# A change to a kernel

A Trainium2 kernel in raw Bass for eight cores. Each change is traced through the code before it is run; then its result is given, and at the end why.

## The inputs

From the reference program:

~~~python
kernel_name = 'mk_seq_preln_d1_jaxref_1024_4d04ab'
def setup_inputs(seed: int = 0):
    np.random.seed(seed)
    _w = jnp.asarray
    def _L0_attn_setup():
        import jax, jax.numpy as jnp
        import numpy as np
        B, S, D = (2, 2048, 1024)
        H = 16
        DH = D // H
        key = jax.random.key(seed)
        k1, k2, k3, k4 = jax.random.split(key, 4)
        scale = 0.02
        x = jax.random.normal(k1, (B, S, D), dtype=jnp.float32)
        W_query = jax.random.normal(k2, (D, D), dtype=jnp.float32) * scale
        W_key = jax.random.normal(k3, (D, D), dtype=jnp.float32) * scale
        W_value = jax.random.normal(k4, (D, D), dtype=jnp.float32) * scale
        return {'x': x, 'W_query': W_query, 'W_key': W_key, 'W_value': W_value}
    _L0_attn_in = _L0_attn_setup()
    def _L0_ffn_setup():
        import jax, jax.numpy as jnp
        import numpy as np
        B, S, D_MODEL, D_HIDDEN = (4, 2048, 1024, 4096)
        def act_quant(x):
            scale = 127.0 / jnp.clip(jnp.max(jnp.abs(x), axis=-1, keepdims=True), 1e-05)
            return jnp.clip(jnp.round(x * scale), -128, 127) / scale
        def weight_quant(w):
            scale = 1.0 / jnp.clip(jnp.mean(jnp.abs(w)), 1e-05)
            return jnp.clip(jnp.round(w * scale), -1, 1) / scale
        def bit_linear(x, w):
            xq = x + jax.lax.stop_gradient(act_quant(x) - x)
            wq = w + jax.lax.stop_gradient(weight_quant(w) - w)
            return jnp.einsum('bsd,hd->bsh', xq, wq)
        def depthwise_conv1d(x_bcl, w, b):
            y = jax.lax.conv_general_dilated(x_bcl, w, window_strides=(1,), padding=[(1, 1)], dimension_numbers=('NCH', 'OIH', 'NCH'), feature_group_count=x_bcl.shape[1])
            return y + b[None, :, None]
        key = jax.random.key(seed)
        ks = jax.random.split(key, 5)
        lim1 = 1.0 / np.sqrt(D_MODEL)
        lim2 = 1.0 / np.sqrt(D_HIDDEN)
        limc = 1.0 / np.sqrt(3.0)
        return {'x': jax.random.normal(ks[0], (B, S, D_MODEL), dtype=jnp.float32), 'w1': jax.random.uniform(ks[1], (D_HIDDEN, D_MODEL), jnp.float32, -lim1, lim1), 'conv_w': jax.random.uniform(ks[2], (D_HIDDEN, 1, 3), jnp.float32, -limc, limc), 'conv_b': jax.random.uniform(ks[3], (D_HIDDEN,), jnp.float32, -limc, limc), 'w2': jax.random.uniform(ks[4], (D_MODEL, D_HIDDEN), jnp.float32, -lim2, lim2)}
    _L0_ffn_in = _L0_ffn_setup()
    _d = {
        "L0_attn_x": _L0_attn_in["x"],
        "L0_attn_W_query": _L0_attn_in["W_query"],
        "L0_attn_W_key": _L0_attn_in["W_key"],
        "L0_attn_W_value": _L0_attn_in["W_value"],
        "L0_ffn_w1": _L0_ffn_in["w1"],
        "L0_ffn_conv_w": _L0_ffn_in["conv_w"],
        "L0_ffn_conv_b": _L0_ffn_in["conv_b"],
        "L0_ffn_w2": _L0_ffn_in["w2"],
    }
    _x0 = _d["L0_attn_x"]
    _d["L0_attn_x"] = jax.random.normal(jax.random.fold_in(jax.random.key(seed), 1), (8, 2048, 1024), dtype=_x0.dtype)
    del _x0
    return _d
~~~

## The kernel

This version passes the check below. Parts that the changes do not touch are left out, as marked.

~~~python
from contextlib import ExitStack
import numpy as np
import concourse.bass as bass
import concourse.mybir as mybir
from concourse.bass_utils import run_bass_kernel_spmd
F32 = mybir.dt.float32
BF16 = mybir.dt.bfloat16
F16 = mybir.dt.float16
F8 = mybir.dt.float8e4
I16 = mybir.dt.int16
AF = mybir.ActivationFunctionType
ALU = mybir.AluOpType
AX = mybir.AxisListType
S = 2048
D = 1024
H = 16
DH = 64
HID = 4096
NCORES = 8
NT = S // 128
GRP = 256
NGRP = S // GRP
VW = DH + 1
QD = 4 * GRP
HR = 12
NP = 8
RP = 8
PM = 3
def unit(t, kind, kc=None):
    at = {"full": ((0, kc, 512),), "a": ((0, 4 * t, 512),),
          "b": ((0, 4 * t + 1, 384), (384, 4 * t + 3, 128)),
          "c": ((256, 4 * t + 2, 256),)}[kind]
    return kind, at
def units_of(t):
    if t == 0:
        return [unit(t, k) for k in "abc"]
    full = [unit(t, "full", kc) for kc in range(4 * t)]
    place = {1: 4, 2: 6, 3: 4}[t]
    seq = full[:1] + [unit(t, "a"), unit(t, "b")] + full[1:]
    return seq[:place] + [unit(t, "c")] + seq[place:]
UNITS = [(t, i) + u for t in range(4) for i, u in enumerate(units_of(t))]
UN = len(UNITS)
NU = NP * UN
FIRST = [n for n, (t, i, kind, at) in enumerate(UNITS) if i == 0]
LAST = FIRST[1:] + [UN]
def unit_of(u):
    hp, s = divmod(u, UN)
    return (hp,) + UNITS[s]
def masked_before(u):
    hp, s = divmod(u, UN)
    return 12 * hp + sum(kind != "full" for t, i, kind, at in UNITS[:s])
def value_slot(u):
    hp, t, i, kind, at = unit_of(u)
    if t == 1:
        return u - i + 6 + i // 2
    return u - i + 5 + i // 2 if i < 4 else u + 3
def units_valued_in(slot):
    return [u for u in range(max(0, slot - 6), min(NU, slot - 2))
            if value_slot(u) == slot]
def build_program():
    nc = bass.Bass("TRN2", target_bir_lowering=False)
    x_h = nc.dram_tensor("x", [S, D], F32, kind="ExternalInput").ap()
    wqk_h = nc.dram_tensor("wqk", [NP, 2, 128, D], F32, kind="ExternalInput").ap()
    wv_h = nc.dram_tensor("wv", [D, D], F32, kind="ExternalInput").ap()
    w1q_h = nc.dram_tensor("w1q", [8, 128, HID], F32, kind="ExternalInput").ap()
    w2p_h = nc.dram_tensor("w2p", [128, 32 * D], F32, kind="ExternalInput").ap()
    convw_h = nc.dram_tensor("convw", [128, 96], F32, kind="ExternalInput").ap()
    convb_h = nc.dram_tensor("convb", [128, 32], F32, kind="ExternalInput").ap()
    idbf_h = nc.dram_tensor("idbf", [128, 128], BF16, kind="ExternalInput").ap()
    idf_h = nc.dram_tensor("idf", [128, 128], F32, kind="ExternalInput").ap()
    mask_h = nc.dram_tensor("mask", [128, 128], BF16, kind="ExternalInput").ap()
    negm_h = nc.dram_tensor("negm", [128, 128], BF16, kind="ExternalInput").ap()
    part32_h = nc.dram_tensor("part32", [128, 128], BF16, kind="ExternalInput").ap()
    onesf_h = nc.dram_tensor("onesf", [128, 128], F32, kind="ExternalInput").ap()
    out_h = nc.dram_tensor("out", [S, D], F32, kind="ExternalOutput").ap()
    x1scr = nc.dram_tensor("x1scr", [S, D], F32, kind="Internal").ap()
    t1scr = nc.dram_tensor("t1scr", [8, 128, HID], F8, kind="Internal").ap()
    t2scr = nc.dram_tensor("t2scr", [128, 32 * D], F8, kind="Internal").ap()
    es = ExitStack()
    with es:
        def sem(name):
            return es.enter_context(nc.semaphore(name))
        def sb(name, shape, dt, at=es):
            return at.enter_context(nc.sbuf_tensor(name, shape, dt))
        def ps(name, shape, dt, at=es):
            return at.enter_context(nc.psum_tensor(name, shape, dt))
# ... lines 87 to 122 left out
        v_epi = sem("v_epi")
        g_x1 = sem("g_x1")
# ... lines 125 to 143 left out
        a_tB = sem("a_tB")
        v_tap = sem("v_tap")
# ... lines 146 to 157 left out
        v_own = sem("v_own")
# ... lines 159 to 201 left out
        PT = sb("PT", [128, RP * 1024], BF16, esA2)
        ctx = sb("ctx", [128, 2 * 512], F32, esA2)
        psS = [ps(f"psS{i}", [128, 1024], F32, esA2) for i in range(2)]
        psPV = ps("psPV", [128, 1024], F32, esA2)
# ... lines 206 to 229 left out
        psM = [ps(f"psM{i}", [128, 512], F32, esB) for i in range(4)]
        psO = [ps(f"psO{i}", [128, 512], F32, esB) for i in range(2)]
        esB.close()
        block = es.enter_context(nc.Block())
        BEFORE = {7: 0, 9: 2, 12: 5, 14: 7}
        ASIDE = {8: 1, 10: 3, 11: 4, 13: 6, 15: 8}
        NASIDE = len(ASIDE)
        HALVES = []
# ... lines 238 to 240 left out
        HALVES = HALVES[:110]
        NSTEP = 64
        MAGIC = 12582912.0
        def wbuf_slot(n):
            return wbuf[:, (n % 2) * 2048:(n % 2 + 1) * 2048]
        def wbuf_landed(e, n):
            e.wait_ge(d_wb[n % 2], 16 * (n // 2 + 1))
        def stepped(e, k):
            if k in ASIDE.values():
                e.wait_ge(a_ws, sum(n <= k for n in ASIDE.values()))
            else:
                e.wait_ge(v_ws, k + 1 - sum(n < k for n in ASIDE.values()))
        def wv_quarter(n):
            return wvst[:, 2 * n * D:2 * (n + 1) * D]
        def t8s_slot(i):
            return t8s[:, (i % 2) * 2048:(i % 2 + 1) * 2048]
        def x1_tile(st):
            return x1[:, D * st:D * (st + 1)]
        def q_chunk(c):
            return (qkE, qkO)[c // 4 % 2][:, 512 * (c % 4):512 * (c % 4 + 1)]
        def k_chunk(c):
            at = S + 512 * (c % 4)
            return (qkE, qkO)[c // 4 % 2][:, at:at + 512]
        def pt_unit(u):
            return PT[:, (u % RP) * 1024:(u % RP + 1) * 1024]
        def batch(i):
            return [0, 1, 2] if i == 0 else [
                st for st in (2 * i + 1, 2 * i + 2) if st < NT]
        def tokens(e, st):
            if st < 5:
                e.wait_ge(g_x1, 4 * (NP - 1) + st // 4 + 1)
                return x1_tile(st)
            e.wait_ge(d_x1t[st % 4], 16 * ((st - 5) // 4 + 1))
            return x1t[:, (st % 4) * D:(st % 4 + 1) * D]
        def lcol(i, k, n):
            at = 48 * (i % 2) + 3 * k
            return lnc[:, at:at + n]
        def pcol(i, k, n):
            if i < 2:
                return lcol(i, k, n)
            at = 384 + 48 * (i % 2) + 3 * k
            return psD[:, at:at + n]
        def hs_quad(q):
            return hs[:, (q % HR) * QD:(q % HR + 1) * QD]
        def tb_quad(q):
            return tb[:, (q % 2) * QD:(q % 2 + 1) * QD]
        def hq_of(g):
            return (hqa, hqb)[g % 2]
        SCALED = {2: (0, 1), 3: (2,), 4: (3, 4), 5: (5,), 6: (6,), 7: (7,)}
        ROUNDED = {3: (0, 1), 4: (2,), 5: (3, 4), 6: (5,), 7: (6,)}
        TAKEN = (1, 3)
        MAXED = (1, 2)
        LASTQ = 8 * (NGRP - 1)
        def value_bank(n):
            return (psV[0], psV[1], psV[2], psK, psQK, psN)[n] if n < 6 \
                else psV[n % 3]
        def attention_over(e):
            e.wait_ge(t_pv, NU)
            e.wait_ge(a_exp, NU)
            e.wait_ge(v_ws, NSTEP - NASIDE)
            e.wait_ge(v_fin, 4)
            e.wait_ge(d_wo[0], 16 * 16)
            e.wait_ge(d_wo[1], 16 * 16)
        def x1_spilled(e):
            for t in range(4):
                e.wait_ge(d_x1s[t], 16)
        @block.sync
        def _(e):
            def load_x(st):
                e.dma_start(out=x1_tile(st), in_=x_h[128 * st:128 * (st + 1), :]
                            ).then_inc(d_x[st], 16)
            def load_wv(n):
                e.dma_start(
                    out=wv_quarter(n).rearrange("p (c d) -> p c d", d=D),
                    in_=wv_h[256 * n:256 * (n + 1), :]
                    .rearrange("(c p) d -> p c d", p=128)
                ).then_inc(d_wv[n], 16)
            def load_w(k):
                if k >= 2:
                    stepped(e, k - 2)
                i = k % 16
                if k // 16 in (1, 3):
                    src = w2p_h[:, 2048 * i:2048 * (i + 1)]
                else:
                    src = w1q_h[i // 2, :, 2048 * (i % 2):2048 * (i % 2 + 1)]
                e.dma_start(out=wbuf_slot(k), in_=src).then_inc(d_wb[k % 2], 16)
# ... lines 327 to 337 left out
            def store_t(i):
                stepped(e, 32 + i)
                if i < 16:
                    dst = t1scr[i // 2, :, 2048 * (i % 2):2048 * (i % 2 + 1)]
                else:
                    dst = t2scr[:, 2048 * (i - 16):2048 * (i - 15)]
                e.dma_start(out=dst, in_=t8s_slot(i)).then_inc(d_wo[i % 2], 16)
            def load_w1(q):
                if q >= 3:
                    e.wait_ge(t_mm1, 4 * (q - 2))
                e.dma_start(
                    out=w1b[:, (q % 3) * 4096:(q % 3 + 1) * 4096],
                    in_=t1scr[q % 8]
                ).then_inc(d_w1[q % 3], 16)
# ... lines 352 to 368 left out
            attention_over(e)
            def load_x1t(st):
                if st >= 9:
                    e.wait_ge(a_xqf, st - 6)
                e.dma_start(out=x1t[:, (st % 4) * D:(st % 4 + 1) * D],
                            in_=x1scr[128 * st:128 * (st + 1), :]
                            ).then_inc(d_x1t[st % 4], 16)
            def load_x1g(u):
                if u >= 2:
                    e.wait_ge(d_out[u % 2], 16 * (u // 2))
                e.dma_start(out=x1g[:, (u % 2) * D:(u % 2 + 1) * D],
                            in_=x1scr[128 * u:128 * (u + 1), :]
                            ).then_inc(d_x1g[u % 2], 16)
            def store_out(u):
                e.wait_ge(v_epi2, 2 * (u + 1))
                e.dma_start(out=out_h[128 * u:128 * (u + 1), :],
                            in_=x1g[:, (u % 2) * D:(u % 2 + 1) * D]
                            ).then_inc(d_out[u % 2], 16)
            for G in range(NGRP + 2):
                for b in range(8):
                    q = 8 * G + b + 2
                    if 3 <= q < 8 * NGRP:
                        load_w1(q)
                    if b == 1 and G >= 3:
                        store_out(2 * (G - 3) + 1)
                    if b == 2 and 3 <= G <= 9:
                        load_x1g(2 * (G - 3) + 3)
                    if b == 5 and G >= 2:
                        store_out(2 * (G - 2))
                    if b == 6 and 2 <= G <= 8:
                        load_x1g(2 * (G - 2) + 2)
                    if b in (5, 6) and 9 <= 2 * G + b + 2 < NT:
                        load_x1t(2 * G + b + 2)
                    if G == 0 and b == 2:
                        e.wait_ge(d_x1s[1], 16)
                        e.wait_ge(d_x1s[2], 16)
                        load_x1t(5)
                        load_x1t(6)
                    if G == 0 and b in (6, 7):
                        load_x1t(b + 1)
                    if G == 1 and b in (4, 5):
                        load_x1g(b - 4)
                    if 8 * G + b in (4, 6, 8, 10):
                        x1_spilled(e)
                        e.wait_ge(a_xqf, 2)
                        q4 = 4 * G + b // 2 - 2
                        e.dma_start(
                            out=w2T[:, 8 * q4 * D:8 * (q4 + 1) * D],
                            in_=t2scr[:, 8 * q4 * D:8 * (q4 + 1) * D]
                        ).then_inc(d_w2, 16)
            store_out(2 * NGRP - 1)
            e.wait_ge(d_out[0], 16 * NGRP)
            e.wait_ge(d_out[1], 16 * NGRP)
        @block.gpsimd
        def _(e):
            def load_wqk(hp, w):
                if 2 * hp + w >= 1:
                    e.wait_ge(g_wqk, 2 * hp + w)
                e.dma_start(out=wqkst[:], in_=wqk_h[hp, w]).then_inc(d_wqk, 16)
            def cast_wqk(hp, w):
                if hp >= 2:
                    e.wait_ge(t_qk, 8 * (hp - 1))
                e.wait_ge(d_wqk, 16 * (2 * hp + w + 1))
                at = ((hp % 2) * 2 + w) * D
                e.tensor_copy(wqkb[:, at:at + 512], wqkst[:, 0:512])
                e.tensor_copy(wqkb[:, at + 512:at + 1024],
                              wqkst[:, 512:1024]).then_inc(g_wqk, 1)
            def square(c, w):
                if c >= 2:
                    e.wait_ge(t_nrm, 2 * (c - 2) + w + 1)
                at = 1024 * w + 512 * (c % 2)
                if w == 0:
                    e.wait_ge(v_q, c + 1)
                    src = q_chunk(c)
                else:
                    e.wait_ge(a_k, c + 1)
                    src = k_chunk(c)
                e.tensor_tensor(sqb[:, at:at + 512], src, src,
                                ALU.mult).then_inc(g_sq, 1)
            own = 0
            def norm_product(c):
# ... lines 450 to 456 left out
                if t == 0:
                    e.tensor_tensor(prod, low, qn[:, at:at + 1], ALU.mult
                                    ).then_inc(g_prod, 1)
                else:
                    before = (kn if t == 1 else kmin)[:, at - 1:at]
                    e.wait_ge(g_own, own)
# ... lines 463 to 467 left out
            def place_bias(d):
                e.wait_ge(a_c, d + 1)
                if d >= 4:
                    e.wait_ge(a_exp, UN * (d // 2 - 2) + LAST[2 * (d % 2) + 1])
                at = 2 * (d % 4)
                e.tensor_scalar(nbias[:, at:at + 2], smalls[:, 26:28], -4.0,
                                -80.0, ALU.mult, ALU.max).then_inc(g_bias, 1)
            def mask_unit(u):
                hp, t, i, kind, at = unit_of(u)
                e.wait_ge(a_exp, u + 1)
                sl = pt_unit(u).rearrange("p (h w) -> p h w", w=512)
                for n, (x0, kc, width) in enumerate(at):
                    part = sl[:, :, x0:x0 + 128]
                    inst = e.tensor_tensor(
                        part, part,
                        maskt[:].unsqueeze(1).to_broadcast([128, 2, 128]),
                        ALU.mult)
                inst.then_inc(g_mask, 1)
            def add_ctx(hp, t):
                it = 4 * hp + t
                e.wait_ge(v_epi, it + 1)
                xsl = x1[:, 4 * t * D:(4 * t + 4) * D].rearrange(
                    "p (m d) -> p m d", d=D)
                for m in range(4):
                    xm = xsl[:, m, 128 * hp:128 * (hp + 1)]
                    inst = e.tensor_tensor(
                        xm, xm, ctx[:, 512 * (it % 2) + 128 * m:
                                    512 * (it % 2) + 128 * (m + 1)], ALU.add)
                inst.then_inc(g_x1, 1)
            def spill_x1(t):
                e.wait_ge(g_x1, 4 * (NP - 1) + t + 1)
                e.dma_start(
                    out=x1scr[512 * t:512 * (t + 1), :]
                    .rearrange("(m p) d -> p m d", p=128),
                    in_=x1[:, 4 * t * D:(4 * t + 4) * D].rearrange(
                        "p (m d) -> p m d", d=D)).then_inc(d_x1s[t], 16)
            def round_first(st):
                e.wait_ge(v_lnc, 1)
                e.wait_ge(g_x1, 4 * (NP - 1) + 1)
                e.wait_ge(t_sc, UN * (NP - 1))
                e.wait_ge(t_nrm, 8 * NP)
                if st >= 1:
                    e.wait_ge(g_xqs, st)
                e.tensor_scalar(xqf[:, (st % 2) * D:(st % 2 + 1) * D],
                                x1_tile(st), lcol(0, 8, 3)[:, st:st + 1],
                                lcol(0, 9, 3)[:, st:st + 1],
                                ALU.mult, ALU.add).then_inc(g_xqf, 1)
# ... lines 515 to 528 left out
            def place_guards():
                e.wait_ge(t_qk, 8 * NP)
                ap = xqT[:].rearrange("p (c s) -> p c s", s=S + 2)
                e.memset(ap[:, :, 0:1], 0.0)
                e.memset(ap[:, :, S + 1:S + 2], 0.0).then_inc(g_guard, 1)
            def cast_wv(n):
                e.wait_ge(d_wv[n], 16)
                if n == 0:
                    e.tensor_copy(Wvb[:, 0:D], wvst[:, 0:D])
                at = (2 * n + 1) * D
                e.tensor_copy(Wvb[:, at:at + D],
                              wvst[:, at:at + D]).then_inc(g_wv, 1)
# ... lines 541 to 610 left out
            def add_taps(q):
                for j in range(4):
                    part = slice(GRP * j, GRP * (j + 1))
                    e.wait_ge(v_tap, 4 * q + j + 1)
                    e.wait_ge(a_tB, 4 * q + j + 1)
                    e.tensor_tensor(hs_quad(q)[:, part], hs_quad(q)[:, part],
                                    tb_quad(q)[:, part],
                                    ALU.add).then_inc(g_add, 1)
            def scale_h(q):
                at = (q // 8 % 2) * GRP
                e.wait_ge(a_srow, q // 8 + 1)
                for j in range(4):
                    part = hs_quad(q)[:, GRP * j:GRP * (j + 1)]
                    inst = e.tensor_tensor(part, part, srow[:, at:at + GRP],
                                           ALU.mult)
                inst.then_inc(g_mul, 1)
# ... lines 627 to 642 left out
        def _(e):
            def turn_ln(st):
                e.wait_ge(a_ln, st + 1)
                if st >= 2:
                    e.wait_ge(v_lnT, st - 1)
                for c in range(8):
                    at = (st % 2) * D + 128 * c
                    inst = e.transpose(psTr[st % 2][:, 128 * c:128 * (c + 1)],
                                       lnst[:, at:at + 128], idbf[:])
                inst.then_inc(t_lntr, 1)
            def value_part(st, nh, part, parts):
                each = 8 // parts
                n = 2 * st + nh
# ... lines 656 to 669 left out
            def values(st):
                e.wait_ge(v_lnT, st + 1)
                value_part(st, 0, 0, 1)
                if st == 3:
                    turn_ln(4)
                value_part(st, 1, 0, 1)
            def values_quarter(n, sts):
                e.wait_ge(g_wv, n + 1)
                if 1 <= n <= 2:
                    e.wait_ge(a_wv, n)
                if n == 3:
                    e.wait_ge(v_wv, 1)
                for st in sts:
                    e.wait_ge(v_lnT, st + 1)
                    value_part(st, 0, n, 4)
                    value_part(st, 1, n, 4)
            def project(c, w, part, parts, bank):
                hp = c // 4
                if part == 0:
# ... lines 689 to 706 left out
            def norms(c, w):
# ... lines 708 to 714 left out
                if (c, w) in ((11, 0), (19, 0)):
                    e.wait_ge(v_fin, 2 if c == 11 else 4)
                bank = psQK if c >= 4 and w == 0 else psN
                at = 1024 * w + 512 * (c % 2)
                e.matmul(bank[:], part32[:], sqb[:, at:at + 512], start=True,
                         stop=True).then_inc(t_nrm, 1)
            def weight_sum(f):
                e.wait_ge(v_q, 12 if f == 0 else 20)
                e.wait_ge(v_fin, 2 * f + 1)
                e.matmul(psQK[:, 0:1], onesf[:], smalls[:, 30:31],
                         start=True, stop=True).then_inc(t_fin, 1)
# ... lines 726 to 750 left out
            def context(u):
                hp, t, i, kind, at = unit_of(u)
                if i == 0 and 4 * hp + t >= 1:
                    e.wait_ge(v_epi, 4 * hp + t)
                if kind != "full" and hp < PM:
                    e.wait_ge(g_mask, masked_before(u) + 1)
# ... lines 757 to 771 left out
            def filler(s):
                if s == 0:
                    e.wait_ge(v_nrm, 8 * NP - 1)
                if s == 9:
                    e.wait_ge(v_nrm, 8 * NP)
                e.matmul((psQK, psN)[s >= 9][:], idbf[:], vaug[:, 0:512],
                         start=True, stop=True, skip_group_check=True)
# ... lines 779 to 851 left out
                    if k == 7:
                        norms(c, 0)
                if hp == NP - 1:
                    filler(s)
                    if s in (29, 32, 35):
                        transpose_xq((s - 29) // 3)
            e.wait_ge(a_exp, NU)
            def first(q):
                e.wait_ge(d_w1[q % 3], 16 * (q // 3 + 1))
                if q % 8 == 0:
                    e.wait_ge(v_xqT, 3)
                    if q >= 8:
                        e.wait_ge(a_xqT, min(2 * (q // 8), NT - 3))
                for j in range(4):
                    n = 4 * q + j
                    if n >= 4:
                        e.wait_ge(a_tB, n - 3)
                        e.wait_ge(v_tap, n - 3)
                    for kc in range(8):
                        at = (q % 3) * 4096 + 512 * kc + 128 * j
                        x0 = (S + 2) * kc + GRP * (q // 8)
                        inst = e.matmul(psM[j][:, 0:GRP + 2],
                                        w1b[:, at:at + 128],
                                        xqT[:, x0:x0 + GRP + 2],
                                        start=(kc == 0), stop=(kc == 7))
                    inst.then_inc(t_mm1, 1)
            def second(g, b):
                m, n, half = b // 4, (b // 2) % 2, b % 2
                o = 4 * g + 2 * m + n
                if half == 0:
                    e.wait_ge(v_hq, 8 * g + 4)
                    if o >= 2:
                        e.wait_ge(v_epi2, o - 1)
                else:
                    e.wait_ge(v_hq, 8 * g + 8)
                for kc in range(16 * half, 16 * half + 16):
                    at = GRP * kc + 128 * m
                    inst = e.matmul(psO[n][:], hq_of(g)[:, at:at + 128],
                                    w2T[:, D * kc + 512 * n:
                                        D * kc + 512 * (n + 1)],
# ... lines 892 to 894 left out
            def turn_max(g):
                at = (g % 2) * GRP
                e.wait_ge(v_max, 8 * (g + 1))
                if g >= 1:
                    e.wait_ge(a_srow, g)
                e.wait_ge(a_xqT, min(2 * g + 2, NT - 3))
                e.transpose(psNb[:, 0:128], amf[:, at:at + 128], idf[:])
                e.transpose(psNb[:, 128:256], amf[:, at + 128:at + 256],
                            idf[:]).then_inc(t_amx, 1)
            def spread_scale(g):
                e.wait_ge(v_dg, g + 1)
                e.matmul(psNb[:, 256:512], onesf[:], dg[:], start=True,
                         stop=True).then_inc(t_bc, 1)
# ... lines 908 to 925 left out
        def _(e):
            own = 0
            def norm1(st):
# ... lines 929 to 931 left out
                e.activation(out=lnA[:, a + 4:a + 5], in_=lnA[:, a + 2:a + 3],
                             func=AF.Ln).then_inc(a_own, 1)
                own += 1
                e.wait_ge(a_own, own)
                e.activation(out=lnA[:, a + 5:a + 6], in_=lnA[:, a + 4:a + 5],
                             func=AF.Exp, scale=-0.5).then_inc(a_own, 1)
                own += 1
                e.wait_ge(a_own, own)
# ... lines 940 to 950 left out
            def cast_wv(n):
                e.wait_ge(d_wv[n], 16)
                e.activation(out=Wvb[:, 2 * n * D:(2 * n + 1) * D],
                             in_=wvst[:, 2 * n * D:(2 * n + 1) * D],
                             func=AF.Identity).then_inc(a_wv, 1)
            def weight_sums(k):
                wbuf_landed(e, k)
                for n in range(2):
                    wsl = wbuf_slot(k)[:, 1024 * n:1024 * (n + 1)]
                    at = 32 + 2 * k + n
                    inst = e.activation(out=wsl, in_=wsl, func=AF.Abs,
                                        accum_out=smalls[:, at:at + 1])
                inst.then_inc(a_ws, 1)
            def bound_root(d):
                nonlocal own
                at = 16 + 2 * (d % 4)
                e.wait_ge(g_prod, 2 * (d + 1))
                e.activation(out=smalls[:, 24:26], in_=smalls[:, at:at + 2],
                             func=AF.Ln).then_inc(a_own, 1)
                own += 1
                e.wait_ge(a_own, own)
                if d >= 1:
                    e.wait_ge(g_bias, d)
                e.activation(out=smalls[:, 26:28], in_=smalls[:, 24:26],
                             func=AF.Exp, scale=0.5).then_inc(a_c, 1)
            def place_v(st):
                n = 2 * st + 1
                e.wait_ge(t_v, n + 1)
                at = (st * H + 8) * VW
                e.activation(
                    out=vaug[:, at:at + 8 * VW].rearrange(
                        "p (h w) -> p h w", w=VW)[:, :, 0:DH],
                    in_=value_bank(n)[:].rearrange("p (h w) -> p h w", w=DH),
                    func=AF.Identity).then_inc(a_v, 1)
            def rstd2(i):
                nonlocal own
                n = len(batch(i))
                e.wait_ge(v_eps2, i + 1)
                e.activation(out=lcol(i, 5, n), in_=lcol(i, 4, n),
                             func=AF.Ln).then_inc(a_own, 1)
                own += 1
                e.wait_ge(a_own, own)
                e.activation(out=lcol(i, 6, n), in_=lcol(i, 5, n), func=AF.Exp,
                             scale=-0.5).then_inc(a_rstd2, 1)
            def round_xq(i, j):
                st = batch(i)[j]
                e.wait_ge(v_lnc, i + 1)
                xs = tokens(e, st)
                if st >= 2:
                    e.wait_ge(g_xqs, st - 1)
                e.activation(out=xqf[:, (st % 2) * D:(st % 2 + 1) * D],
                             in_=xs, func=AF.Identity, scale=lcol(i, 8, 3)[:, j:j + 1],
                             bias=lcol(i, 9, 3)[:, j:j + 1]).then_inc(a_xqf, 1)
            def place_xqT(st):
                e.wait_ge(t_xqtr, st + 1)
                e.activation(
                    out=xqT[:].rearrange("p (c s) -> p c s", s=S + 2)[
                        :, :, 1 + 128 * st:1 + 128 * (st + 1)],
                    in_=psTb[:].rearrange("p (c w) -> p c w", w=128),
                    func=AF.Identity).then_inc(a_xqT, 1)
            def place_k(c, bank):
                e.wait_ge(t_qk, 2 * c + 2)
                e.activation(out=k_chunk(c), in_=bank[:],
                             func=AF.Identity).then_inc(a_k, 1)
            def exponent(u):
                hp, t, i, kind, at = unit_of(u)
# ... lines 1017 to 1022 left out
                e.activation(
                    out=pt_unit(u).rearrange("p (h w) -> p h w", w=512)[
                        :, :, at[0][0]:512],
                    in_=psS[u % 2][:].rearrange("p (h w) -> p h w", w=512)[
                        :, :, at[0][0]:512],
                    func=AF.Exp, scale=0.125,
                    bias=nbias[:, it % 8:it % 8 + 1]).then_inc(a_exp, 1)
            norm1(0)
# ... lines 1031 to 1037 left out
            for st in range(NT):
# ... lines 1039 to 1043 left out
                if st == 4 or st % 4 == 3 and st > 3:
                    place_k(0 if st == 4 else st // 4, psK)
                if st in ASIDE:
                    weight_sums(ASIDE[st])
                if st == 15:
                    bound_root(0)
            for slot in range(NU):
# ... lines 1051 to 1058 left out
                if hp == NP - 1:
                    if s == 22:
                        rstd2(0)
                    if s == 34:
                        rstd2(1)
            attention_over(e)
            e.wait_ge(d_conv, 32)
            def taps(q):
                if q >= HR:
                    e.wait_ge(v_hq, q - HR + 1)
                if q >= 2:
                    e.wait_ge(g_add, 4 * (q - 1))
                for j in range(4):
                    hh = 4 * (q % 8) + j
                    e.wait_ge(t_mm1, 4 * q + j + 1)
                    e.activation(out=hs_quad(q)[:, GRP * j:GRP * (j + 1)],
                                 in_=psM[j][:, 2:GRP + 2], func=AF.Identity,
                                 scale=convw[:, 3 * hh + 2:3 * hh + 3],
                                 bias=convb[:, hh:hh + 1])
                    e.activation(out=tb_quad(q)[:, GRP * j:GRP * (j + 1)],
                                 in_=psM[j][:, 0:GRP], func=AF.Identity,
                                 scale=convw[:, 3 * hh:3 * hh + 1]
                                 ).then_inc(a_tB, 1)
            def silu(q):
                e.wait_ge(g_add, 4 * (q + 1))
                e.activation(out=hs_quad(q), in_=hs_quad(q),
                             func=AF.Silu).then_inc(a_silu, 1)
            def place_srow(g):
                e.wait_ge(t_bc, g + 1)
                if g >= 2:
                    e.wait_ge(g_mul, 8 * (g - 1))
                e.activation(out=srow[:, (g % 2) * GRP:(g % 2 + 1) * GRP],
                             in_=psNb[:, 256:512],
                             func=AF.Identity).then_inc(a_srow, 1)
            for G in range(NGRP + 1):
                for b in range(8):
                    if b == TAKEN[G > 0] + 3 and G < 7:
                        place_xqT(2 * G + 3)
                    if b == TAKEN[G > 0] + 4 and G < 6:
                        place_xqT(2 * G + 4)
                    if G < NGRP:
                        taps(8 * G + b)
                    if 1 <= 8 * G + b <= 8 * NGRP:
                        silu(8 * G + b - 1)
                    if b == MAXED[G == NGRP] + 1 and G >= 1:
                        place_srow(G - 1)
                    if b == 1 and 1 <= G < 7:
                        rstd2(G + 1)
                    if b == TAKEN[G > 0] and G < 7:
                        round_xq(G + 1, 0)
                    if b == TAKEN[G > 0] + 1 and G < 6:
                        round_xq(G + 1, 1)
        @block.vector
        def _(e):
            own = 0
            def done(inst):
                nonlocal own
                inst.then_inc(v_own, 1)
                own += 1
            def settled():
                e.wait_ge(v_own, own)
            def moments(st):
# ... lines 1121 to 1134 left out
            def cast_wv(n):
                e.wait_ge(d_wv[n], 16)
                e.tensor_copy(Wvb[:, 2 * n * D:(2 * n + 1) * D],
                              wvst[:, 2 * n * D:(2 * n + 1) * D]
                              ).then_inc(v_wv, 1)
            def place_ln(st):
                e.wait_ge(t_lntr, st + 1)
                e.tensor_copy(
                    ln1T[:].rearrange("p (c s) -> p c s", s=S)[
                        :, :, 128 * st:128 * (st + 1)],
                    psTr[st % 2][:].rearrange("p (c w) -> p c w", w=128)
                ).then_inc(v_lnT, 1)
            def place_v(st):
                n = 2 * st
                e.wait_ge(t_v, n + 1)
                at = st * H * VW
                e.tensor_copy(
                    vaug[:, at:at + 8 * VW].rearrange(
                        "p (h w) -> p h w", w=VW)[:, :, 0:DH],
                    value_bank(n)[:].rearrange("p (h w) -> p h w", w=DH)
                ).then_inc(v_v, 1)
            def place_q(c):
                e.wait_ge(t_qk, 2 * c + 1)
                e.tensor_copy(q_chunk(c), psQK[:]).then_inc(v_q, 1)
            def largest_norm(c, w):
                e.wait_ge(t_nrm, 2 * c + w + 1)
                bank = psQK if c >= 4 and w == 0 else psN
                to = (qn, kn)[w][:, c % 8:c % 8 + 1]
                e.tensor_reduce(to, bank[:], AX.X, ALU.max, negate=True
                                ).then_inc(v_nrm, 1)
            def normalize_ctx(it):
# ... lines 1166 to 1170 left out
                if it >= 1:
                    e.wait_ge(v_epi, it)
                done(e.reciprocal(recb[:].rearrange("p (h m) -> p h m", m=4),
                                  pv[:, :, :, DH]))
                settled()
                if it >= 2:
                    e.wait_ge(g_x1, it - 1)
                cx = ctx[:, 512 * (it % 2):512 * (it % 2 + 1)].rearrange(
                    "p (m h d) -> p h m d", h=2, d=DH)
                e.tensor_tensor(
                    cx, pv[:, :, :, 0:DH],
                    recb[:].rearrange("p (h m) -> p h m", m=4).unsqueeze(
                        3).to_broadcast([128, 2, 4, DH]),
                    ALU.mult).then_inc(v_epi, 1)
            def weight_half(k, n):
                wsl = wbuf_slot(k)[:, 1024 * n:1024 * (n + 1)]
# ... lines 1187 to 1209 left out
            def sum_columns(f):
                stepped(e, 16 * f + 15)
                e.wait_ge(a_ws, NASIDE)
                if f == 1:
                    e.wait_ge(t_fin, 1)
                e.tensor_reduce(smalls[:, 30:31],
                                smalls[:, 32 + 32 * f:64 + 32 * f], AX.X,
                                ALU.add).then_inc(v_fin, 1)
            def mean_weight(f):
                scol = 8 + 2 * f
                e.wait_ge(t_fin, f + 1)
                done(e.tensor_scalar(smalls[:, scol + 1:scol + 2], psQK[:, 0:1],
                                     1.0 / float(D * HID), 1e-5, ALU.mult,
                                     ALU.max))
                settled()
                e.reciprocal(smalls[:, scol:scol + 1],
                             smalls[:, scol + 1:scol + 2]).then_inc(v_fin, 1)
            def place_xqT(st):
                e.wait_ge(t_xqtr, st + 1)
                e.tensor_copy(
                    xqT[:].rearrange("p (c s) -> p c s", s=S + 2)[
                        :, :, 1 + 128 * st:1 + 128 * (st + 1)],
                    psTb[:].rearrange("p (c w) -> p c w", w=128)
                ).then_inc(v_xqT, 1)
            def moments2(i, j):
                xs = tokens(e, batch(i)[j])
                e.bn_stats(bn6b[:, 12 * j:12 * j + 6], xs[:, 0:512])
                done(e.bn_stats(bn6b[:, 12 * j + 6:12 * j + 12], xs[:, 512:1024]))
                settled()
                mv = lnc[:, 48 * (i % 2) + 2 * j:48 * (i % 2) + 2 * j + 2]
                done(e.bn_aggr(mv, bn6b[:, 12 * j:12 * j + 12]))
            def largest(i, j):
                xs = tokens(e, batch(i)[j])
                done(e.tensor_reduce(pcol(i, 2, 3)[:, j:j + 1], xs, AX.X,
                                     ALU.max))
            def smallest(i, j):
                xs = tokens(e, batch(i)[j])
                done(e.tensor_reduce(pcol(i, 3, 3)[:, j:j + 1], xs, AX.X,
                                     ALU.max, negate=True))
            def mean_of(i, n):
                at = 48 * (i % 2)
                return lnc[:, at:at + 2 * n].rearrange(
                    "p (n k) -> p n k", k=2)[:, :, 0]
            def var_of(i, n):
                at = 48 * (i % 2)
                return lnc[:, at:at + 2 * n].rearrange(
                    "p (n k) -> p n k", k=2)[:, :, 1]
            def variance(i):
                n = len(batch(i))
                settled()
                e.tensor_scalar_add(lcol(i, 4, n), var_of(i, n),
                                    1e-5).then_inc(v_eps2, 1)
# ... lines 1262 to 1325 left out
            for slot in range(NU + 8):
# ... lines 1327 to 1351 left out
                if hp == NP - 1:
                    if s in (9, 14, 18):
                        moments2(0, (9, 14, 18).index(s))
                    if s in (10, 15, 19):
                        largest(0, (10, 15, 19).index(s))
                    if s in (11, 17, 21):
                        smallest(0, (11, 17, 21).index(s))
                    if s == 21:
                        variance(0)
                    if s == 25:
                        factors(0)
                    if s in (26, 31):
                        moments2(1, (26, 31).index(s))
                    if s in (27, 32):
                        largest(1, (27, 32).index(s))
                    if s in (28, 33):
                        smallest(1, (28, 33).index(s))
                    if s == 33:
                        variance(1)
                    if s in (30, 33):
                        place_xqT((s - 30) // 3)
                if slot == NU:
                    place_xqT(2)
                    factors(1)
                for h in range(HALVES.count(slot)):
                    n = HALVES.index(slot) + h
                    weight_half(9 + n // 2, n % 2)
            attention_over(e)
            e.wait_ge(d_conv, 32)
            def taps(q, js):
                for j in js:
                    hh = 4 * (q % 8) + j
                    sl = hs_quad(q)[:, GRP * j:GRP * (j + 1)]
                    e.wait_ge(a_tB, 4 * q + j + 1)
                    e.scalar_tensor_tensor(
                        sl, psM[j][:, 1:GRP + 1],
                        convw[:, 3 * hh + 1:3 * hh + 2], sl, ALU.mult,
                        ALU.add).then_inc(v_tap, 1)
            def widen_max(q):
                at = (q // 8 % 2) * GRP
                top = amf[:, at:at + GRP]
                e.wait_ge(a_silu, q + 1)
                rows = hs_quad(q).rearrange("p (c s) -> p s c", c=4)
                if q % 8 == 0:
                    if q >= 16:
                        e.wait_ge(t_amx, q // 8 - 1)
                    e.tensor_reduce(top, rows, AX.X, ALU.max,
                                    apply_absolute_value=True
                                    ).then_inc(v_max, 1)
                else:
                    e.wait_ge(v_max, q)
                    done(e.tensor_reduce(psD[:, 0:GRP], rows, AX.X, ALU.max,
                                         apply_absolute_value=True))
                    settled()
                    e.tensor_tensor(top, psD[:, 0:GRP], top, ALU.max
                                    ).then_inc(v_max, 1)
            def token_scale(g):
# ... lines 1409 to 1427 left out
            def scale_last(q):
                e.wait_ge(a_srow, NGRP)
                quad = hs_quad(q).rearrange("p (j s) -> p j s", s=GRP)
                done(e.tensor_tensor(
                    quad, quad, psNb[:, 256:512].unsqueeze(1).to_broadcast(
                        [128, 4, GRP]), ALU.mult))
            def round_h(q):
                g, b = divmod(q, 8)
                if q < LASTQ:
                    e.wait_ge(g_mul, q + 1)
                elif b % 2 == 0:
                    e.wait_ge(g_mul, LASTQ + b // 2 + 1)
                else:
                    settled()
                if q == 0:
# ... lines 1443 to 1448 left out
            def add_out(o):
                u, n = divmod(o, 2)
                g, m = divmod(u, 2)
                xsl = x1g[:, (u % 2) * D + 512 * n:(u % 2) * D + 512 * (n + 1)]
                dq = 2 * (g % 4) + m
                e.wait_ge(t_mm2, o + 1)
                e.wait_ge(d_x1g[u % 2], 16 * (u // 2 + 1))
                e.wait_ge(v_deq, g + 1)
                e.scalar_tensor_tensor(xsl, psO[n][:], amc[:, dq:dq + 1], xsl,
                                       ALU.mult, ALU.add).then_inc(v_epi2, 1)
            done(e.tensor_copy(psD[:, 256:384], idf[:]))
            settled()
            for G in range(NGRP + 2):
                for b in range(8):
                    if G < NGRP:
                        taps(8 * G + b, (0,))
                    if G < 6:
                        if b == 4:
                            moments2(G + 2, 0)
                        if b == 5:
                            largest(G + 2, 0)
                        if b == 6:
                            smallest(G + 2, 0)
                        if b == 7 and G < 5:
                            moments2(G + 2, 1)
                    if 1 <= G < 7:
                        if b == 0 and G < 6:
                            largest(G + 1, 1)
                        if b == 1 and G < 6:
                            smallest(G + 1, 1)
                        if b == 0:
                            variance(G + 1)
                    if G < NGRP:
                        taps(8 * G + b, (1,))
                    if b == 0 and G >= 3:
                        add_out(4 * (G - 3) + 3)
                    if b in (2, 4, 6) and G >= 2:
                        add_out(4 * (G - 2) + b // 2 - 1)
                    if G < NGRP:
                        taps(8 * G + b, (2, 3))
                    if b == 0 and 2 <= G <= NGRP:
# ... lines 1490 to 1496 left out
                    if 1 <= G < NGRP:
                        for k in ROUNDED.get(b, ()):
                            round_h(8 * (G - 1) + k)
                    if G == NGRP and 3 <= b < 7:
# ... lines 1501 to 1507 left out
_PROG_CACHE = {}
def _get_program():
    if 0 not in _PROG_CACHE:
        _PROG_CACHE[0] = build_program()
    return _PROG_CACHE[0]
# ... lines 1513 to 1550 left out
def kernel(L0_attn_x, L0_attn_W_query, L0_attn_W_key, L0_attn_W_value,
           L0_ffn_w1, L0_ffn_conv_w, L0_ffn_conv_b, L0_ffn_w2):
    in_maps = make_inputs(L0_attn_x, L0_attn_W_query, L0_attn_W_key,
                          L0_attn_W_value, L0_ffn_w1, L0_ffn_conv_w,
                          L0_ffn_conv_b, L0_ffn_w2)
    nc = _get_program()
    res = run_bass_kernel_spmd(nc, in_maps, core_ids=list(range(NCORES)))
    out = np.stack([np.asarray(r["out"]) for r in res.results], axis=0)
    return out.astype(np.float32)
~~~

## The check

Each version is built for the chip and then run in the instruction-level simulator with its race detector on. The run must end, and the outputs must be finite and agree with the reference within bounds. A version can fail by a data race, a semaphore race, a deadlock, NaN or inf, wrong values, a read of memory that it has not written, or a refusal by the build. The simulator fills memory that was never written with NaN and refuses most reads of bytes that still belong to an earlier tile. The race detector takes semaphore waits and drains, with what follows from them, as order. Queue order serves between TensorE's matmuls and transposes, except in the row-tile case below; on another engine it does not order a compute instruction's write after an earlier compute instruction's read, whatever the distance. It also counts as data races, when nothing orders them, two engines on one PSUM bank and 32-partition quadrant, reads included; two matmuls from different row tiles of one tiling mode into one bank and quadrant; and two Pool instructions in which different Q7 cores both read or both write the same 16 partitions, the cores being counted from each operand's start partition. A wait on an engine's compute instruction covers its earlier compute instructions. Most reads of SBUF or PSUM bytes last written under another tensor's name are refused, padding included.

## Change 1, to the kernel above

~~~diff
--- before.py
+++ after.py
@@ -290,10 +290,17 @@
         ROUNDED = {3: (0, 1), 4: (2,), 5: (3, 4), 6: (5,), 7: (6,)}
         TAKEN = (1, 3)
         MAXED = (1, 2)
+        EARLY = {1: ((0, 2, 0),), 2: ((1, 2, 0), (2, 2, 0)), 3: ((0, 2, 1),),
+                 4: ((1, 2, 1), (2, 2, 1)), 5: ((0, 3, 0),),
+                 6: ((1, 3, 0), (2, 3, 0)),
+                 7: ((0, 3, 1), (1, 3, 1), (2, 3, 1))}
         LASTQ = 8 * (NGRP - 1)
+        SIX = 64
         def value_bank(n):
             return (psV[0], psV[1], psV[2], psK, psQK, psN)[n] if n < 6 \
                 else psV[n % 3]
+        def hidden(n):
+            return (psM + psO)[n % 6] if n < SIX else psM[n % 4]
         def attention_over(e):
             e.wait_ge(t_pv, NU)
             e.wait_ge(a_exp, NU)
@@ -399,13 +406,13 @@
                         load_x1g(2 * (G - 2) + 2)
                     if b in (5, 6) and 9 <= 2 * G + b + 2 < NT:
                         load_x1t(2 * G + b + 2)
-                    if G == 0 and b == 2:
+                    if G == 0 and b in (0, 2):
+                        e.wait_ge(v_epi, 4 * NP)
+                        e.wait_ge(g_x1, 4 * NP)
                         e.wait_ge(d_x1s[1], 16)
                         e.wait_ge(d_x1s[2], 16)
-                        load_x1t(5)
-                        load_x1t(6)
-                    if G == 0 and b in (6, 7):
-                        load_x1t(b + 1)
+                        load_x1t(b + 5)
+                        load_x1t(b + 6)
                     if G == 1 and b in (4, 5):
                         load_x1g(b - 4)
                     if 8 * G + b in (4, 6, 8, 10):
@@ -864,13 +871,14 @@
                         e.wait_ge(a_xqT, min(2 * (q // 8), NT - 3))
                 for j in range(4):
                     n = 4 * q + j
-                    if n >= 4:
-                        e.wait_ge(a_tB, n - 3)
-                        e.wait_ge(v_tap, n - 3)
+                    before = n - 6 if n < SIX else n - 4
+                    if before >= 0:
+                        e.wait_ge(a_tB, before + 1)
+                        e.wait_ge(v_tap, before + 1)
                     for kc in range(8):
                         at = (q % 3) * 4096 + 512 * kc + 128 * j
                         x0 = (S + 2) * kc + GRP * (q // 8)
-                        inst = e.matmul(psM[j][:, 0:GRP + 2],
+                        inst = e.matmul(hidden(n)[:, 0:GRP + 2],
                                         w1b[:, at:at + 128],
                                         xqT[:, x0:x0 + GRP + 2],
                                         start=(kc == 0), stop=(kc == 7))
@@ -1072,11 +1080,13 @@
                     hh = 4 * (q % 8) + j
                     e.wait_ge(t_mm1, 4 * q + j + 1)
                     e.activation(out=hs_quad(q)[:, GRP * j:GRP * (j + 1)],
-                                 in_=psM[j][:, 2:GRP + 2], func=AF.Identity,
+                                 in_=hidden(4 * q + j)[:, 2:GRP + 2],
+                                 func=AF.Identity,
                                  scale=convw[:, 3 * hh + 2:3 * hh + 3],
                                  bias=convb[:, hh:hh + 1])
                     e.activation(out=tb_quad(q)[:, GRP * j:GRP * (j + 1)],
-                                 in_=psM[j][:, 0:GRP], func=AF.Identity,
+                                 in_=hidden(4 * q + j)[:, 0:GRP],
+                                 func=AF.Identity,
                                  scale=convw[:, 3 * hh:3 * hh + 1]
                                  ).then_inc(a_tB, 1)
             def silu(q):
@@ -1102,7 +1112,10 @@
                         silu(8 * G + b - 1)
                     if b == MAXED[G == NGRP] + 1 and G >= 1:
                         place_srow(G - 1)
-                    if b == 1 and 1 <= G < 7:
+                    if b == 1 and G == 1:
+                        rstd2(2)
+                        rstd2(3)
+                    if b == 1 and 3 <= G < 7:
                         rstd2(G + 1)
                     if b == TAKEN[G > 0] and G < 7:
                         round_xq(G + 1, 0)
@@ -1384,7 +1397,7 @@
                     sl = hs_quad(q)[:, GRP * j:GRP * (j + 1)]
                     e.wait_ge(a_tB, 4 * q + j + 1)
                     e.scalar_tensor_tensor(
-                        sl, psM[j][:, 1:GRP + 1],
+                        sl, hidden(4 * q + j)[:, 1:GRP + 1],
                         convw[:, 3 * hh + 1:3 * hh + 2], sl, ALU.mult,
                         ALU.add).then_inc(v_tap, 1)
             def widen_max(q):
@@ -1462,7 +1475,12 @@
                 for b in range(8):
                     if G < NGRP:
                         taps(8 * G + b, (0,))
-                    if G < 6:
+                    if G == 0:
+                        for part, i, j in EARLY.get(b, ()):
+                            (moments2, largest, smallest)[part](i, j)
+                        if b == 6:
+                            variance(2)
+                    if 2 <= G < 6:
                         if b == 4:
                             moments2(G + 2, 0)
                         if b == 5:
@@ -1471,7 +1489,9 @@
                             smallest(G + 2, 0)
                         if b == 7 and G < 5:
                             moments2(G + 2, 1)
-                    if 1 <= G < 7:
+                    if G == 1 and b == 0:
+                        variance(3)
+                    if 3 <= G < 7:
                         if b == 0 and G < 6:
                             largest(G + 1, 1)
                         if b == 1 and G < 6:
~~~

### Trace

1. Hunks in order.
   - Tables `EARLY` and `SIX = 64` are added, with `hidden(n)`: `(psM + psO)[n % 6]` below 64, `psM[n % 4]` from 64.
   - sync: loads of x1t tiles 5 and 6 move from b=2 to b=0, and 7 and 8 from b=6, 7 to b=2, with new waits `v_epi >= 32` and `g_x1 >= 32`.
   - TensorE `first`: the bank becomes `hidden(n)`, and the waits look back 6 below n=64, else 4.
   - ScalarE `taps` reads `hidden`; `rstd2(2)` and `rstd2(3)` both sit at G=1, b=1.
   - VectorE `taps` reads `hidden`; statistics of batches 2 and 3 move into G=0, `variance(2)` to G=0 b=6 and `variance(3)` to G=1 b=0.

2. Rotation by hand. n=0..3 use psM[0..3], n=4 psO[0], n=5 psO[1], n=6 psM[0].
   - At n=6, `before` = 0, so the waits are `a_tB >= 1` and `v_tap >= 1`. That is the reader pair of n=0, the earlier owner of psM[0].
   - Middle: n=40 gives 40%6=4, psO[0]; the waits of 35 cover index 34, also psO[0].
   - n=63 uses psM[3], waits 58, and covers 57 (57%6=3).
   - Seam: n=64 uses psM[0] and waits 61, covering n=60 (60%6=0). n=65, 66 and 67 take psM[1..3], last owned by 61, 62 and 63, each covered. From n=68 the lookback of 4 is the plain rotation.
   Scalar and vector readers use the same index `4*q+j`, and the vector read waits `a_tB`, so those two do not meet in a bank.

3. Handing psO back to `second`. Its last hidden owners are n=58 and n=59 (q=14). `second(0, 0)` waits `v_hq >= 4`, which vector gives at G=1, b=5 (`ROUNDED` has 5: (3, 4)), before `taps(14)` at b=6. So that wait alone does not cover n=58. If `first(16)` precedes it on the queue, the wait of 61 at n=64 covers both banks, because a TensorE wait precedes all later queue entries. The TensorE loop placing `second` is among lines 908 to 925, left out, and the inside of `second` partly so. `add_out(0)` stands at G=2, b=2, which fits `second(G-2, b)` in G=2. The order inside b=0 cannot be read, so this stays open and is not counted as a certain fault.

4. Taking psO over from attention. `psM` and `psO` are allocated from `esB`, six banks. The attention stack `esA2` holds `psS` (two tensors of 4096 bytes, four banks) and `psPV` (two banks). PSUM has 8 banks, as the Trainium skill's PSUM page states. `psQK` and `psN`, both used in attention, make the other two; `psNb` and `psD` of the second phase take their place, so the six `psM` and `psO` banks fall on the six esA2 banks. In declaration order psM[0..3] falls on psS and psO[0..1] on psPV. Placement lines 206 to 229 are left out, but the old guard fits: `e.wait_ge(a_exp, NU)` stands before `first`, and `exponent` is the reader of psS.

5. Who last reads psPV? `normalize_ctx(31)` on vector reads `pv`, ending in `.then_inc(v_epi, 1)`, so `v_epi` = 32 marks it. Does anything TensorE waits on before n=4 imply it?
   - q=0: `d_w1[0] >= 16`, `v_xqT >= 3`. q=1: `d_w1[1] >= 16`.
   - n=4 and n=5: `before` = -2 and -1, so no tap wait.
   Before the change n=4 waited `v_tap >= 1`, and vector taps come after its whole attention loop; moreover psO was first written by `second`, after `v_hq`. Both protections are gone for the first psO write.

6. Does `v_xqT >= 3` imply it? The third increment is `place_xqT(2)` under `if slot == NU:`. UN = 3+7+11+15 = 36, so NU = 288. The last unit u=287 has t=3, i=14, and `value_slot` gives 290. Its context matmuls are scheduled at slot 290 on TensorE. The vector loop runs to slot 295 (`range(NU + 8)`), which points to `normalize_ctx(31)` sitting after slot 288, behind `place_xqT(2)`. The calling lines 1327 to 1351 are left out, but the extra slots after 288 have no other visible use than that tail. An increment of `v_xqT` covers earlier vector instructions, not later ones. The input side does not tie it either: tiles 0 to 2 come through `round_first`, which waits only `g_x1 >= 29`.

7. Does `d_w1[1] >= 16` imply it? In the sync loop `load_w1` begins at q=3, so loads 0 to 2 lie before `attention_over(e)`, in lines 352 to 368, left out. `attention_over` itself waits t_pv, a_exp, v_ws, v_fin and d_wo, with no v_epi. No printed line gives `v_epi >= 32` to TensorE ahead of n=4. `context` waits only `v_epi >= 31` for it=31.

8. Consequence: `first(1)`, j=0, writes psO[0] with `start=True` while `normalize_ctx(31)` may still be reading the same bank across the partitions. The PSUM page of the Trainium skill says the hardware does not arbitrate such a meeting and raises a collision. The 32 matmuls of q=0 delay the write but are not order.

9. Remaining: x1t loads. The old b=2 loads came behind `load_w1(4)`, which needs `t_mm1 >= 8`, and n=4 then implied `v_tap >= 1`. At b=0 neither holds, and the new `v_epi` and `g_x1` waits replace them. `d_x1s[1]` and `d_x1s[2]` cover tiles 5 to 8 in DRAM. x1t slots are 1, 2, 3, 0, and `load_x1t(9)` still waits `a_xqf >= 3`. No cycle: both new counts come from vector and Pool instructions ahead of their second-phase loops.

10. Remaining: statistics. `EARLY` gives moments, largest and smallest for (2,0), (2,1), (3,0), (3,1) once each. Batch 2 uses lnc columns 0 on and psD 384 on, batch 3 columns 48 on and psD 432 on. The moments columns of batch 3 differ from columns 24 to 29 of its half, still read by `round_xq(1, j)`. `variance(2)` at b=6 follows all of batch 2; `variance(3)` at G=1 b=0 gives `v_eps2` = 4, met by `rstd2(3)` at scalar G=1, b=1. Batches 4 on keep their old places: `moments2(4, 0)` at G=2 and `variance(4)` at G=3. `factors` is partly left out. This part closes on `v_eps2`.

11. Weighing: rotation, token loads and statistics hold on the printed lines. The `second` hand-back depends on an unseen order. The first psO writes at n=4 and n=5 have lost every visible link to `v_epi >= 32`, and that comes first in time. The forecast is a PSUM race between `first(1)` and the last `normalize_ctx`, with the unseen placement and schedule lines as the remaining doubt.

Verdict before the run: it fails with a data race (chance of passing: 27 in 100).

### Result

The version failed with a data race.

~~~text
PsumBankConflict: PSUM bank conflict (core 0): DVE READ(psPV) and the earlier PE WRITE(psO0) both use PSUM bank 6, partitions 0-31, and nothing orders them: the earlier instruction is PE instruction #4033 and engine DVE is only synchronized with PE instructions through #3998.
Prior Instruction I-7459 :  PE Matmult out=[dt.float32@psO0_set:[[512, 128], [1, 258]]] in=[dt.bfloat16@xqT_set+4100:[[16400, 128], [1, 258]], dt.float8e4@w1b_set+5120:[[12288, 128], [1, 128]]] start_tensor_calc=False stop_tensor_calc=False tile_size=(128, 128) tile_position=(0, 0) 
Current Instruction I-14805 : DVE Reciprocal out=[dt.float32@recb_set:[[8, 128], [1, 8]]] in=[dt.float32@psPV_set+64:[[1024, 128], [512, 2], [65, 4]]]  update:S[v_own]++1
~~~

## Trying a fix

Steps 5 to 8 found it: PE #4033, I-7459, is q=1, j=0, kc=2, writing psO0 over psPV in bank 6; I-14805 is the reciprocal of `normalize_ctx`. TensorE needs `v_epi >= 32` before n=4. Step 3's open return of psO to `second` gets a tap wait.

~~~diff
--- before.py
+++ after.py
@@ -872,4 +872,6 @@
                 for j in range(4):
                     n = 4 * q + j
+                    if n == 4:
+                        e.wait_ge(v_epi, 4 * NP)
                     before = n - 6 if n < SIX else n - 4
                     if before >= 0:
@@ -889,4 +891,6 @@
                 if half == 0:
                     e.wait_ge(v_hq, 8 * g + 4)
+                    if g == 0:
+                        e.wait_ge(v_tap, SIX - 4)
                     if o >= 2:
                         e.wait_ge(v_epi2, o - 1)
~~~

The wait for 32 covers both vector reads of psPV before n=4, and n=5 follows on the queue. No cycle shows, since `normalize_ctx(31)` needs only attention work. `v_tap >= 60` covers n=58 and 59, with their scalar reads through `a_tB`; it could deadlock only if `second(0, 0)` stood before `first(14)`, which is unlikely. The earlier x1t loads and unseen `factors` lines remain the main risk. Chance of passing: 79 in 100.

The patched version passed the check.

The run confirms that `v_epi >= 32` before n=4 removes the reported race, and that is a cure; the patched version was not run on a chip. It gives up any overlap of the n=4 and n=5 matmuls with the last `normalize_ctx`. The wait could also stand beside `e.wait_ge(a_exp, NU)`, but would then hold n=0 to 3 too. The need of the `v_tap` hunk is unproven.

## Why change 1 failed

The deciding rule, two engines on one bank and quadrant need an order, is in the message and the Trainium skill's PSUM page. Before the change n=4 waited `v_tap >= 1`, given after the attention loop, and `psO` was first written after `v_hq >= 4`. By that page a chip could be harmed: if the two meet, the collision raises an error and the read mostly gets wrong data, and if the write comes first, the sums are overwritten.

The trace in hindsight. Steps 5 to 7 decided it, and they hold. The bank placement in step 4 and the late `normalize_ctx(31)` in step 6 rested on left-out lines; the message confirms that `psO0` and `psPV` share a bank, and its PE counts fit the late read. Step 3's doubt about n=58 and n=59 stays undecided: the patched version adds a wait there, so its pass does not show whether the kernel already had that order. The pass clears steps 9 and 10 for the check, as the token loads and early statistics stay.

To carry over. When a bank rotation is widened onto banks that an earlier phase used under another tensor's name, check the first write of each newly added bank, where the look-back wait is skipped, for a wait, direct or through other waits, that orders it after the earlier phase's last accesses of that bank.
